# A change to a kernel

A Trainium2 kernel in raw Bass. Each change is traced through the code before it is run; then its result is given, and at the end why.

## The inputs

From the reference program:

~~~python
kernel_name = 'mk_gnn_resnorm_d4_gnn_r8_b8c20f'
~~~

The reference program's inputs, by name, type and shape:

~~~text
x: float32 [6250, 128]
src: int32 [206250]
dst: int32 [206250]
edge_attr_64: float32 [206250, 64]
L0_gnn_W_gat: float32 [128, 128]
L0_gnn_att_src: float32 [4, 32]
L0_gnn_att_dst: float32 [4, 32]
L0_gnn_bias: float32 [128]
L0_gnn_W_skip: float32 [128, 128]
L1_gnn_W_l: float32 [128, 128]
L1_gnn_b_l: float32 [128]
L1_gnn_W_r: float32 [128, 128]
L2_gnn_W1: float32 [128, 32]
L2_gnn_b1: float32 [32]
L2_gnn_W2: float32 [32, 128]
L2_gnn_b2: float32 [128]
L3_gnn_W1: float32 [320, 128]
L3_gnn_b1: float32 [128]
L3_gnn_W2: float32 [128, 128]
L3_gnn_b2: float32 [128]
L3_gnn_Wg: float32 [256, 128]
L3_gnn_bg: float32 [128]
L3_gnn_Wt: float32 [256, 128]
L3_gnn_bt: float32 [128]
L3_gnn_gamma: float32 [128]
L3_gnn_beta: float32 [128]
~~~

## The kernel

This version passes the check below. Parts that the changes do not touch are left out, as marked.

~~~python
from contextlib import ExitStack
import concourse.bass as bass
from concourse import mybir
ALU = mybir.AluOpType
ACT = mybir.ActivationFunctionType
AX = mybir.AxisListType
F32 = mybir.dt.float32
BF16 = mybir.dt.bfloat16
I32 = mybir.dt.int32
P = 128
EPS = 1e-5
BIG = float(2.0 ** 100)
SLOPE = 0.2
NO_NODE = 20000
UNROLL = 32
# ... lines 16 to 21 stand in the diff
FINE = 256
LIN = 7
XW = 132
AW = 133
def gnn(nc, A, out):
    N, DF = A["x"].shape
    E = A["src"].shape[0]
    DE = A["edge_attr_64"].shape[1]
    H, C = A["att_src"].shape
    HID = A["L2_W1"].shape[1]
    G = -(-N // P)
    T = -(-E // P)
    FULL = N // P
    TAIL = N - FULL * P
    STEPS = -(-(T + G - 1) // UNROLL) * UNROLL
    BODIES = STEPS // UNROLL
    CH = STEPS // P
    HI = G
    AC = SUB * HI
# ... lines 41 to 45 left out
    LAST = E - P
# ... lines 47 to 49 left out
    assert AC <= 512 and ASTEPS >= T + SG + 1 and (G - 1) % 3 == 0 and T <= 2048
    def dram(name, shape, dt):
        return nc.dram_tensor(name, shape, dt).ap()
    dst_pad = dram("dst_pad", [TP, P], I32)
    src_pad = dram("src_pad", [TP, P], I32)
    src_steps = dram("src_steps", [P, STEPS], I32)
# ... lines 56 to 61 stand in the diff
    tab_y1 = dram("tab_y1", [G * P, HID], F32)
    tab_y2 = dram("tab_y2", [G * P, HID], F32)
    tab_ps = dram("tab_ps", [G * P, P], F32)
    with ExitStack() as ctx:
        def sb(name, shape, dt=F32):
            return ctx.enter_context(nc.sbuf_tensor(name, shape, dt))
        def sem(name):
            return ctx.enter_context(nc.semaphore(name))
        X = sb("X", [P, G, P])
        ACC = sb("ACC", [P, G, AW])
        region = sb("region", [P, G * (XW + 2 * P)])
        TA = region[:, 0:G * XW].rearrange("p (g c) -> p g c", g=G)
        TB = region[:, G * XW:G * (XW + P)].rearrange("p (g c) -> p g c", g=G)
        TC = region[:, G * (XW + P):].rearrange("p (g c) -> p g c", g=G)
        region16 = region[:].bitcast(BF16)
        parts = region16[:, 0:G * 3 * P]
        acols = region16[:, G * 3 * P:G * 3 * P + 3 * P // SUB * AC].rearrange("p (b c) -> p b c", b=3)
        node_ad = sb("node_ad", [P, G, 2 * H])
        node_as = sb("node_as", [P, G, H])
        node_max = sb("node_max", [P, G, H])
        stat = sb("stat", [P, 4, G])
        count = sb("count", [P, G])
# ... lines 84 to 103 stand in the diff
        cmp = setup[:, 2 * VCH * P:3 * VCH * P]
        dg = setup[:, 3 * VCH * P:4 * VCH * P].rearrange("p (c v) -> p c v", c=VCH)
        first_i = setup[0:1, 4 * VCH * P:4 * VCH * P + T].bitcast(I32)
        first = setup[0:1, 0:T]
        vcol = sb("vcol", [P, 2, VCH])
        sidx = sb("sidx", [P, 5, CH])
# ... lines 110 to 117 stand in the diff
        for room in (ACC[:].rearrange("p g a -> p (g a)").bitcast(BF16), region16):
            LO.append(room[:, 0:4 * P].rearrange("p (k c) -> p k c", k=4))
# ... lines 120 to 138 stand in the diff
        p_self = tc[:, 2 * ACH * P + G * H:2 * ACH * P + 2 * G * H].rearrange("p (g h) -> p g h", g=G)
        flat = got[:].rearrange("p r w -> p (r w)")
        stage = flat[:, 0:LIN * P].rearrange("p (j c) -> p j c", j=LIN)
        xT = flat[:, LIN * P:2 * LIN * P].rearrange("p (j c) -> p j c", j=LIN)
        PS = ctx.enter_context(nc.psum_tensor("PS", [P, 8, 512], F32))
        ps_flat = PS[:].rearrange("p b c -> p (b c)")
        lin_in = ps_flat[:, 0:LIN * P].rearrange("p (j c) -> p j c", j=LIN)
        lin_o = ps_flat[:, 1024:1024 + LIN * 2 * P].rearrange("p (j c) -> p j c", j=LIN)
        s_in = sem("inputs_landed")
# ... lines 148 to 160 left out
        s_steps = sem("step_tables_written")
# ... lines 162 to 164 left out
        s_slot = sem("gather_slot_free")
# ... lines 166 to 174 left out
        s_tabw = sem("table_written")
# ... lines 176 to 189 left out
        class Pass:
            def __init__(self, name):
                self.idx = [sem(f"{name}_indices_landed{i}") for i in range(UNROLL // QUARTER)]
                self.got = [sem(f"{name}_gathered{i}") for i in range(RING)]
                self.d = sem(f"{name}_onehot_ready")
                self.seg = sem(f"{name}_segment_sums_ready")
                self.done = sem(f"{name}_step_done")
        main, fall = Pass("edge"), Pass("fallback")
        s_d, s_seg, s_done = main.d, main.seg, main.done
# ... lines 199 to 202 left out
        s_dT = sem("onehot_transposed")
        s_dTc = sem("onehotT_stored")
        s_ex = sem("expanded")
# ... lines 206 to 219 stand in the diff
        ag16 = sb("ag16", [P, ACH], mybir.dt.int16)
        BATCHES = STEPS // BATCH
        IN_BODY = UNROLL // BATCH
        def free(ap, w):
            return ap.unsqueeze(2).to_broadcast([P, ap.shape[1], w])
        def across(ap, n):
            return ap.unsqueeze(1).to_broadcast([P, n, ap.shape[1]])
        def part_table(w):
            return parts[:, 0:G * 3 * w].rearrange("p (g k c) -> p g k c", g=G, k=3)
        def at_start(i, k, n):
# ... lines 230 to 235 stand in the diff
            for j in range(3):
                group(0, j)
            with eng.Fori(1, (G - 1) // 3) as i:
                for j in range(3):
                    group(i, j)
            group((G - 1) // 3, 0)
        def choose(eng, d, dense, general):
            reg = eng.alloc_register(f"most_edges{d}")
            eng.load([reg], flag_i[0:1, 0:1])
            most = eng.snap(reg, min_val=0, max_val=1 << 24)
# ... lines 246 to 251 left out
        def _(sp):
# ... lines 253 to 257 left out
            for pad, lst, f in ((dst_pad, A["dst"], 0), (src_pad, A["src"], 1)):
                pf = pad.rearrange("t p -> (t p)")
                body = (T - 1) * P
                sp.dma_start(pf[0:body].rearrange("(a b) -> a b", b=P), lst[0:body].rearrange("(a b) -> a b", b=P)).then_inc(s_pad, 16)
                sp.dma_start(pad[T - 1:TP, :], fill[0:TP - T + 1, f, :]).then_inc(s_pad1, 16)
# ... lines 263 to 267 left out
            for n, w in enumerate(("gatT", "skipT", "WlT", "WrT")):
                sp.dma_start(wts[:, n, :], A[w]).then_inc(s_in, 16)
            sp.dma_start(wts[:, 4, 0:HID], A["L2_W1"]).then_inc(s_in, 16)
            sp.dma_start(wts[0:HID, 5, :], A["L2_W2"]).then_inc(s_in, 16)
            sp.dma_start(wts[:, 6, :], A["L3_W1"][0:P]).then_inc(s_in, 16)
            sp.dma_start(wts[:, 7, :], A["L3_W1"][P:2 * P]).then_inc(s_in, 16)
            sp.dma_start(wts[:, 8, :], A["L3_W2"]).then_inc(s_in, 16)
            sp.dma_start(wts[:, 9, :], A["L3_Wg"][0:P]).then_inc(s_in, 16)
# ... lines 276 to 282 stand in the diff
                sp.dma_start(rows[:, n, 0:row.shape[0]], row.partition_broadcast(P)).then_inc(s_in, 16)
            sp.wait_ge(s_tix, 3)
            with nc.allow_non_contiguous_dma(reason="small tables"):
                sp.dma_start(group_steps.rearrange("a (c p) -> p (a c)", p=P), tile_i[:, 0, :]).then_inc(s_steps, 16)
                sp.dma_start(base_steps.rearrange("a (c p) -> p (a c)", p=P), tile_i[:, 2, :]).then_inc(s_steps, 16)
                sp.wait_ge(s_atix, 2)
                sp.dma_start(asteps.rearrange("a (c p) -> p (a c)", p=P), ag16[:, :]).then_inc(s_steps, 16)
# ... lines 290 to 297 stand in the diff
                sp.wait_ge(s_tabr, n)
                sp.dma_start(tab.rearrange("(g p) f -> p g f", p=P), view).then_inc(s_tabw, 16)
            def first_indices(S, p):
                if p:
                    sp.wait_ge(S.done, p * STEPS)
                for r in range(UNROLL // QUARTER):
                    sp.dma_start(idx[:, r * QUARTER:(r + 1) * QUARTER], src_steps[:, r * QUARTER:(r + 1) * QUARTER]).then_inc(S.idx[r], 16)
            def refresh(S, p, i, r):
                sp.wait_ge(S.done, i * UNROLL + (r + 1) * QUARTER)
                at = (i - p * BODIES + 1) * UNROLL + r * QUARTER
                sp.dma_start(idx[:, r * QUARTER:(r + 1) * QUARTER], src_steps[:, bass.ds(at, QUARTER)]).then_inc(S.idx[r], 16)
# ... lines 309 to 326 left out
            def column_body(p, i, peeled, last):
                part = ABODY[p] // (UNROLL // QUARTER)
                at, behind = (part - 1, 1) if p == 0 else (part // 2, 2)
# ... lines 330 to 349 left out
            def dense(d):
                def load(i, j):
                    n = d * G + 3 * i + j
                    if not (isinstance(i, int) and i == 0):
                        sp.wait_ge(s_dmm, n - 2)
                    at = (3 * i + j) * (P // SUB) + 1
                    sp.dma_start(acols[:, j, :].rearrange("p (g c) -> p g c", g=P // SUB), adj[:, bass.ds(at, P // SUB), :]).then_inc(s_aload[j], 16)
                sp.wait_ge(s_parts, d + 1)
                dense_groups(sp, load)
            for d, (tab, view) in enumerate(((tab_x, X[:, :, :]), (tab_y1, Y), (tab_y2, Y))):
                write_table(2 + d, tab, view)
                sp.wait_ge(s_tabw, 16 * (2 + d))
                if d == 0:
# ... lines 363 to 390 stand in the diff
            sp.wait_ge(s_out, 32)
        @block.gpsimd
        def _(pool):
            nc.gpsimd.memset(fill[:, 0, :], NO_NODE).then_inc(s_fill, 1)
            nc.gpsimd.memset(fill[:, 1, :], 0).then_inc(s_fill, 1)
            nc.gpsimd.memset(ident[:], 0.0).then_inc(s_pool, 1)
            exact = dict(allow_small_or_imprecise_dtypes=True)
            nc.gpsimd.iota(iota[:], [[1, P]], base=0, channel_multiplier=0, **exact).then_inc(s_iota, 1)
            nc.gpsimd.iota(iota16[:], [[1, AC]], base=0, channel_multiplier=0, **exact).then_inc(s_iota, 1)
            nc.gpsimd.iota(sidx[:, 0, 0:CH], [[P, CH]], base=0, channel_multiplier=1, **exact).then_inc(s_iota, 1)
            nc.gpsimd.iota(atile[:, 0, :], [[P, ACH]], base=0, channel_multiplier=1, **exact).then_inc(s_iota, 1)
            nc.gpsimd.iota(vcol[:, 0, :], [[SUB * P, VCH]], base=SUB, channel_multiplier=SUB, **exact).then_inc(s_iota, 1)
            nc.gpsimd.iota(srow, [[1, VCH * P]], base=1, channel_multiplier=0, **exact).then_inc(s_iota, 1)
# ... lines 404 to 408 left out
            def tile_gather(cc, index):
                for f, pad in enumerate((dst_pad, src_pad)):
                    if cc >= 2:
                        pool.wait_ge(s_tf, 2 * (cc - 2) + f + 1)
                    nc.gpsimd.indirect_dma_start(
                        out=tile_rows[:, cc % 2, f, :], out_offset=None, in_=pad,
                        in_offset=bass.IndirectOffsetOnAxis(ap=index, axis=0)).then_inc(s_trow[2 * (cc % 2) + f], 16)
# ... lines 416 to 420 left out
            def gathers(S, p, tab, w, written):
                pool.wait_ge(s_tabw, 16 * written)
                def body(i, first):
                    for k in range(UNROLL):
                        r = k // QUARTER
                        if k % QUARTER == 0:
                            pool.wait_ge(S.idx[r], i * 16 + 16)
                        if not (first and p == 0 and k < RING):
                            pool.wait_ge(S.done, i * UNROLL + k - RING + 1)
                        pool.sem_inc(s_slot, 1)
                        nc.gpsimd.indirect_dma_start(
                            out=got[:, k % RING, 0:w], out_offset=None, in_=tab,
                            in_offset=bass.IndirectOffsetOnAxis(ap=idx[:, k:k + 1], axis=0)).then_inc(S.got[k % RING], 16)
                body(p * BODIES, True)
                with pool.Fori(p * BODIES + 1, (p + 1) * BODIES) as i:
                    body(i, False)
            gathers(main, 0, tab_proj, XW, 1)
            gathers(main, 1, tab_proj, XW, 1)
            pool.wait_ge(s_flag, 1)
# ... lines 440 to 446 stand in the diff
            first = p * BODIES
            beside = ABODY[p] if sub else 0
            behind = eng is nc.scalar or (eng is nc.tensor and p == 1)
# ... lines 450 to 455 left out
            def body(i, peeled):
                for k in range(UNROLL):
                    if k % 16 == 0 and loads:
                        loads(i, k // 16)
                    if not behind:
                        adjacency(i, k)
                    for lag, fn in stages:
                        if k >= lag:
                            fn(i, k - lag)
                        elif not peeled:
                            fn(i - 1, k - lag + UNROLL)
                    if behind:
                        adjacency(i, k)
# ... lines 469 to 472 left out
            most = max(lag for lag, _ in stages)
# ... lines 474 to 479 left out
        def group_loader(eng, p, lag, name):
            regs = [eng.alloc_register(f"{name}{k}") for k in range(16)]
            def loads(i, n):
                eng.load(regs, gtab[0:1, bass.ds((i - p * BODIES) * UNROLL + 16 * n + 16 - lag, 16)])
            def group(k):
                return eng.snap(regs[(k + lag) % 16], min_val=0, max_val=G - 1)
            return loads, group, regs
        def small_loader(eng, p, name):
            regs = [eng.alloc_register(f"{name}{k}") for k in range(16)]
            def loads(i, n):
                eng.load(regs, atab[0:1, bass.ds(adjacency_step(p, i, 16 * n) + 16, 16)])
            def group(k):
                return eng.snap(regs[k % 16], min_val=0, max_val=SG)
# ... lines 493 to 498 left out
        LINEARS = (
# ... lines 500 to 511 left out
        def _(pe):
# ... lines 513 to 545 left out
            def segment_sum(S, w, rhs, ready, paired=False):
                base = BODIES if S is main else 0
                def fn(i, k):
                    ready(i, k)
                    if paired:
                        if k % 2 == 0 and not opens(1, i, k, 4):
                            pe.wait_ge(S.done, i * UNROLL + k - 2)
                    elif not opens(base // BODIES, i, k, 2):
                        pe.wait_ge(S.done, i * UNROLL + k - 1)
                    nc.tensor.matmul(sums_bank(k, w, paired), D[:, k % DRING, :], rhs(k), start=True, stop=True).then_inc(S.seg, 1)
                return fn
# ... lines 557 to 583 left out
                def fn(i, kb):
                    b = adjacency_step(p, i, kb)
                    g = small(kb)
                    pe.wait_ge(s_ahot, 2 * b + 2)
                    if not at_start(i, kb, 2):
                        pe.wait_ge(s_acp, b - 1)
                    nc.tensor.matmul(PS[:, bass.ds(((g + 1) & 3) + 2, 1), 0:AC].rearrange("p a c -> p (a c)"), zero16[:], KEY[p][:, kb % 4, :],
                                     start=True, stop=False, skip_group_check=True)
                    nc.tensor.matmul(PS[:, bass.ds((g & 3) + 2, 1), 0:AC].rearrange("p a c -> p (a c)"), LO[p][:, kb % 4, :], KEY[p][:, kb % 4, :],
                                     start=False, stop=False, skip_group_check=True).then_inc(s_amm, 1)
# ... lines 594 to 597 left out
            loads, group, regs = group_loader(pe, 1, 4, "peg")
            def expand_scores(i, k):
                if k % BATCH == 0:
# ... lines 601 to 604 left out
                    for j in range(BATCH):
                        mm = nc.tensor.matmul(PS[:, 1, j * 2 * H:(j + 1) * 2 * H], DT[:, j, :],
# ... lines 607 to 617 left out
            def dense(d, w):
                table = part_table(w)
                pe.wait_ge(s_parts, d + 1)
                def multiply(i, j):
# ... lines 622 to 625 left out
                    for h in range(HI):
                        mm = nc.tensor.matmul(PS[:, j, 0:3 * w], cols[:, :, h], table[:, h, :, :].rearrange("p k c -> p (k c)"),
                                              start=(h == 0), stop=(h == HI - 1))
                    mm.then_inc(s_dmm, 1)
# ... lines 630 to 634 left out
            nc.tensor.transpose(PS[0:1, 0, 0:P], flag[:, 0:1], ident[:]).then_inc(s_flagf, 1)
            pe.wait_ge(s_flag, 1)
            linear_after = {0: (1, 2, 3), 1: (), 2: (4, 5)}
            for d, w in enumerate((P, HID, HID)):
                choose(pe, d, lambda: dense(d, w),
# ... lines 640 to 668 stand in the diff
        def _(act):
            act.sem_inc(s_linX, 1)
            requests = [0]
            def serve(out_, in_, func, scale=1.0):
# ... lines 673 to 675 left out
            def linear(L):
                tab = LINEARS[L][0]
                act.wait_ge(s_linr, L + 1)
                with act.Fori(L * NL, (L + 1) * NL) as i:
                    act.wait_ge(s_linT, i + 1)
                    nc.scalar.copy(stage, tab[:, bass.ds((i - L * NL) * LIN, LIN), 0:P]).then_inc(s_linw, 1)
                    act.wait_ge(s_linT, i + 2)
                    act.wait_ge(s_linY, i + 1)
                    nc.scalar.copy(xT, lin_in).then_inc(s_linX, 1)
# ... lines 685 to 693 left out
            def store_onehotT(i, k):
# ... lines 695 to 707 left out
            def column_copier(p):
                loads, small, regs = small_loader(act, p, f"aca{p}_")
                def fn(i, kb):
                    b = adjacency_step(p, i, kb)
                    g = small(kb)
                    if not at_start(i, kb, 1):
                        act.wait_ge(s_acp, b)
                    act.wait_ge(s_amm, b + 1)
                    if not at_start(i, kb, 6):
                        act.wait_ge(s_adma[(kb - 6) % 8], adjacency_step(p, i, 0) * 2 + 16 * ((kb - 6) // 8 + 1))
                    nc.scalar.copy(astage[:, bass.ds((g + 7) & 7, 1), :].rearrange("p a c -> p (a c)"),
                                   PS[:, bass.ds(((g + 3) & 3) + 2, 1), 0:AC].rearrange("p a c -> p (a c)")).then_inc(s_acp, 1)
# ... lines 720 to 727 left out
            def weights(i, k):
                if k % BATCH == 0:
# ... lines 730 to 734 left out
                    nc.scalar.activation(p4[:, slot], z4[:, slot, 2], ACT.Exp).then_inc(s_p, 1)
# ... lines 736 to 743 left out
            serve(TA[:, :, 0:P], TA[:, :, 0:P], ACT.Tanh)
            norm()
            linear(3)
# ... lines 747 to 763 stand in the diff
            serve(TC, TC, ACT.Tanh)
            norm()
            norm()
        @block.vector
        def _(dve):
            v = nc.vector
            dve.sem_inc(s_linO, 2)
# ... lines 771 to 773 left out
            def link(ins):
                chain[0] += 1
                ins.then_inc(s_chain, 1)
                dve.wait_ge(s_chain, chain[0])
# ... lines 778 to 781 left out
            def linear():
                L = linears[0]
# ... lines 784 to 792 left out
                        ins = v.tensor_tensor(o, o, y, ALU.add) if mode == "add" else v.tensor_copy(o, y)
                        ins.then_inc(s_linO, 2 // len(outs))
                dve.wait_ge(s_linO, 2 * (L + 1) * NL + 2)
            def layernorm(Z, scratch):
# ... lines 797 to 804 left out
                link(v.tensor_tensor(Z, Z, free(stat[:, 3, :], P), ALU.mult))
            def row(n, w=P):
                return across(rows[:, n, 0:w], G)
# ... lines 808 to 813 stand in the diff
                link(v.tensor_scalar(nident[:, h, :], ident[:], -BIG, None, ALU.mult))
            dve.wait_ge(s_dst, 32)
            link(v.tensor_copy(first, first_i))
            dve.sem_inc(s_vrow, 1)
# ... lines 818 to 822 left out
            dve.sem_inc(s_vrow, 1)
# ... lines 824 to 845 left out
            def tile_columns(first_c, chunks, convert, outs):
                lo, hi = 2 * first_c, 2 * (first_c + chunks)
                for n in range(lo, hi + 2):
# ... lines 849 to 854 left out
                    if n >= lo + 2:
                        m = n - 2
                        dve.wait_ge(s_tt, m + 1)
                        at = (m - lo) // 2 * P
                        v.tensor_copy(outs[m % 2][:, at:at + P], PS[:, 2 + m % 2, 0:P]).then_inc(s_tc, 1)
# ... lines 860 to 865 stand in the diff
            def column_or_place(c, b, f):
                if f == 0:
                    return v.tensor_scalar(tile_f[:, b, 0, :], tile_rows[:, b, 0, :], atile[:, 3, c:c + 1], None, ALU.subtract)
                return v.tensor_copy(tile_f[:, b, 1, :], tile_rows[:, b, 1, :])
            tile_columns(CH, ACH, column_or_place, (akey, alo))
# ... lines 871 to 877 left out
            def onehot(S, p):
                def fn(i, k):
                    if k % BATCH == 0:
                        g = i * UNROLL + k
                        if S is main and p == 0:
                            if not at_start(i, k, DRING):
                                dve.wait_ge(s_max, g + BATCH - DRING)
                        elif S is main:
                            if not opens(1, i, k, DRING):
                                dve.wait_ge(S.seg, g - STEPS + BATCH - DRING)
                        elif not at_start(i, k, DRING):
                            dve.wait_ge(S.seg, g + BATCH - DRING)
                        at, slot = (i - p * BODIES) * UNROLL + k, k % DRING
                        v.tensor_tensor(D[:, slot:slot + BATCH, :], across(iota[:], BATCH), free(dloc[:, bass.ds(at, BATCH)], P),
                                        ALU.is_equal).then_inc(S.d, BATCH)
# ... lines 893 to 907 left out
            loads, group, regs = group_loader(dve, 0, 6, "dvg")
# ... lines 909 to 930 left out
                def fn(i, kb):
                    b = adjacency_step(p, i, kb)
                    if kb % 2 == 0 and not at_start(i, kb, 4):
                        dve.wait_ge(s_amm, b - 2)
                    v.tensor_scalar(LO[p][:, kb % 4, :], iota16[:, 0:P], alo[:, bass.ds(b, 1)], None, ALU.is_equal).then_inc(s_ahot, 1)
                    v.tensor_scalar(KEY[p][:, kb % 4, :], iota16[:], akey[:, bass.ds(b, 1)], None, ALU.is_equal).then_inc(s_ahot, 1)
# ... lines 937 to 952 left out
            def add_sums(S, w, group, paired=False):
                def fn(i, k):
                    g = i * UNROLL + k
                    if not paired:
                        dve.wait_ge(S.seg, g + 1 - (STEPS if S is main else 0))
                    elif k % 2 == 0:
                        dve.wait_ge(S.seg, g + 2 - STEPS)
                    if not at_start(i, k, 1):
                        dve.wait_ge(S.done, g)
                    a = ACC[:, bass.ds(group(k), 1), 0:w].rearrange("p a c -> p (a c)")
                    v.tensor_tensor(a, a, sums_bank(k, w, paired), ALU.add).then_inc(S.done, 1)
                return fn
# ... lines 965 to 1023 left out
            def neighbour_sums(d, V, w):
# ... lines 1025 to 1045 left out
                most = dve.alloc_register(f"most_edges{d}")
# ... lines 1047 to 1073 left out
            dve.sem_inc(s_tabr, 1)
            neighbour_sums(2, Y, HID)
            dve.wait_ge(s_tabw, 16 * 4)
# ... lines 1077 to 1080 left out
            link(v.tensor_tensor(TC[:, :, 0:HID], hid, free(dinv[:], HID), ALU.mult))
            linear()
            link(v.tensor_tensor(ta, ta, row(5), ALU.add))
            link(v.scalar_tensor_tensor(out=X[:], in0=ta, scalar=0.0, in1=X[:], op0=ALU.max, op1=ALU.add))
            layernorm(X[:], TC)
# ... lines 1086 to 1102 stand in the diff
            link(v.tensor_tensor(TC, free(count[:], P), row(7), ALU.mult))
            link(v.tensor_tensor(ta, ta, TC, ALU.add))
            link(v.tensor_tensor(ta, ta, free(rcount[:], P), ALU.mult))
            linear()
# ... lines 1107 to 1127 left out
def kernel(**inputs):
# ... lines 1129 to 1132 left out
    arrays, A = {}, {}
# ... lines 1134 to 1137 left out
    for key, a in arrays.items():
        A[key[3:]] = nc.dram_tensor(key, a.shape, mybir.dt.from_np(a.dtype), kind="ExternalInput").ap()
# ... lines 1140 to 1143 left out
~~~

## The check

Each version is built for the chip and then run in the instruction-level simulator with its race detector on. The run must end, and the outputs must be finite and agree with the reference within bounds. A version can fail by a data race, a semaphore race, a deadlock, NaN or inf, wrong values, a read of memory that it has not written, or a refusal by the build. The simulator fills memory that was never written with NaN and refuses most reads of bytes that still belong to an earlier tile.

## Change 1, to the kernel above

~~~diff
--- before.py
+++ after.py
@@ -16,6 +16,9 @@
 RING = 16
 DRING = 16
 BATCH = 4
+SLOTS = 32
+ROWS = 8
+WORK = 9536
 QUARTER = 8
 SUB = 8
 ABODY = (16, 32)
@@ -56,6 +59,7 @@
     group_steps = dram("group_steps", [1, STEPS], I32)
     asteps = dram("asteps", [1, ACH * P], mybir.dt.int16)
     base_steps = dram("base_steps", [1, STEPS], I32)
+    place_rows = dram("place_rows", [STEPS, P], BF16)
     adj = dram("adj", [P, SG + 1, AC], BF16)
     tab_proj = dram("tab_proj", [G * P, XW], F32)
     tab_x = dram("tab_x", [G * P, P], F32)
@@ -84,20 +88,40 @@
         rcount = sb("rcount", [P, G])
         dinv = sb("dinv", [P, G])
         dloc = sb("dloc", [P, STEPS])
-        srcs = sb("srcs", [P, STEPS], I32)
+        srcs = sb("srcs", [P, STEPS + UNROLL], I32)
         gtab = sb("gtab", [1, 16 + STEPS + UNROLL], I32)
         atab = sb("atab", [1, 16 + ACH * P + 32], mybir.dt.int16)
         iota = sb("iota", [P, P])
         ident = sb("ident", [P, P])
-        nident = sb("nident", [P, H, P], BF16)
         iota16 = sb("iota16", [P, AC], mybir.dt.float16)
         flag = sb("flag", [P, 2])
         flag_i = sb("flag_i", [1, 1], I32)
         ones = sb("ones", [P, P])
         wts = sb("wts", [P, 14, P])
         rows = sb("rows", [P, 12, P])
-        fill = sb("fill", [8, 2, P], I32)
-        astage = sb("astage", [P, 8, AC], BF16)
+        work = sb("work", [P, WORK])
+        class Room:
+            def __init__(self, space):
+                self.space, self.at = space, 0
+            def take(self, n, dt=F32):
+                words = n if dt in (F32, I32) else n // 2
+                a = self.space[:, self.at:self.at + words]
+                self.at += words
+                assert self.at <= self.space.shape[1], (self.at, self.space.shape)
+                return a if dt == F32 else a.bitcast(dt)
+        early = Room(work[:])
+        got = early.take(RING * XW).rearrange("p (r w) -> p r w", r=RING)
+        D = early.take(DRING * P).rearrange("p (r c) -> p r c", r=DRING)
+        astage = early.take(8 * AC, BF16).rearrange("p (k c) -> p k c", k=8)
+        nident = early.take(H * P, BF16).rearrange("p (h c) -> p h c", h=H)
+        tile_rows = early.take(4 * P, I32).rearrange("p (a b c) -> p a b c", a=2, b=2)
+        tile_f = early.take(4 * P).rearrange("p (a b c) -> p a b c", a=2, b=2)
+        place16 = early.take(2 * P, BF16).rearrange("p (a c) -> p a c", a=2)
+        fill = early.take(2 * P, I32)[0:8].rearrange("p (a c) -> p a c", a=2)
+        m4 = early.take(4 * H).rearrange("p (k h) -> p k h", k=4)
+        z4 = early.take(6 * BATCH * H).rearrange("p (a b j h) -> p a b j h", a=2, b=3, j=BATCH)
+        p4 = early.take(2 * BATCH * H).rearrange("p (a j h) -> p a j h", a=2, j=BATCH)
+        msg = early.take(4 * AW).rearrange("p (k w) -> p k w", k=4)
         setup = ACC[:].rearrange("p g a -> p (g a)")
         trow = setup[:, 0:VCH * P]
         pos = setup[:, VCH * P:2 * VCH * P]
@@ -110,8 +134,6 @@
         tile_i = sb("tile_i", [P, 3, CH], I32)
         atile = sb("atile", [P, 4, ACH])
         atile_i = sb("atile_i", [P, ACH], I32)
-        tile_rows = sb("tile_rows", [P, 2, 2, P], I32)
-        tile_f = sb("tile_f", [P, 2, 2, P])
         alo = TC.rearrange("p g c -> p (g c)")[:, 0:ACH * P]
         akey = TC.rearrange("p g c -> p (g c)")[:, ACH * P:2 * ACH * P]
         LO, KEY = [], []
@@ -120,19 +142,29 @@
             KEY.append(room[:, 4 * P:4 * P + 4 * AC].rearrange("p (k c) -> p k c", k=4))
         zero16 = sb("zero16", [P, P], BF16)
         idx = sb("idx", [P, UNROLL], I32)
-        got = sb("got", [P, RING, XW])
-        D = sb("D", [P, DRING, P])
-        DT = tile_f[:].rearrange("p a b c -> p (a b) c")
+        DT = tile_f.rearrange("p a b c -> p (a b) c")
         diag = setup[:, 2048:2048 + 4 * H * P].rearrange("p (k h e) -> p k h e", k=4, h=H)
         ND = setup[:, 4096:4096 + 8 * P // 2].bitcast(BF16).rearrange("p (k c) -> p k c", k=8)
-        m4 = sb("m4", [P, 4, H])
-        z4 = sb("z4", [P, 2, 3, BATCH, H])
-        p4 = sb("p4", [P, 2, BATCH, H])
-        msg = sb("msg", [P, 4, AW])
-        ef = sb("ef", [P, 8, DE])
-        efT = sb("efT", [DE, 2, P])
-        pre = sb("pre", [P, 2, P])
-        silu_out = sb("silu_out", [P, 2, P])
+        late = Room(work[:])
+        edge_got = late.take(SLOTS * P).rearrange("p (q j c) -> p q j c", j=BATCH, c=P)
+        ef = late.take(16 * DE).rearrange("p (q j f) -> p q j f", q=4, j=BATCH)
+        silu_out = late.take(4 * BATCH * P)
+        silu_low = late.take(2 * BATCH * P)
+        places = late.take(2 * ROWS * P, BF16).rearrange("p (b j e) -> p b j e", b=2, j=ROWS)
+        spare = Room(region[:, G * P // 2:G * XW])
+        silu_end = spare.take(2 * BATCH * P, BF16).rearrange("p (q j c) -> p q j c", q=2, j=BATCH)
+        efT = spare.take(2 * 2 * P).rearrange("p (q k e) -> p q k e", q=2, k=2)
+        hot = spare.take(16 * P, BF16).rearrange("p (q j c) -> p q j c", q=4, j=BATCH)
+        hotT = spare.take(2 * BATCH * P, BF16).rearrange("p (q j e) -> p q j e", q=2, j=BATCH)
+        def batches(flat_ap, n):
+            return flat_ap.rearrange("p (q j c) -> p q j c", q=n, j=BATCH)
+        def top_half(flat_ap):
+            return flat_ap.bitcast(BF16).rearrange("p (n two) -> p n two", two=2)[:, :, 1]
+        silu_top, low_top = batches(top_half(silu_out), 4), batches(top_half(silu_low), 2)
+        silu_out, silu_low = batches(silu_out, 4), batches(silu_low, 2)
+        dst_top = top_half(region[:, G * XW:G * (XW + P)]).rearrange("p (g c) -> p g c", g=G)
+        dst_mid = top_half(region[:, G * (XW + P):]).rearrange("p (g c) -> p g c", g=G)
+        dst_end = region[:, 0:G * P // 2].bitcast(BF16).rearrange("p (g c) -> p g c", g=G)
         tc = TC.rearrange("p g c -> p (g c)")
         Y = TB.rearrange("p g c -> p (g c)")[:, 0:G * HID].rearrange("p (g c) -> p g c", g=G)
         s0 = tc[:, 2 * ACH * P:2 * ACH * P + G * H].rearrange("p (g h) -> p g h", g=G)
@@ -206,14 +238,26 @@
         s_z = sem("logit_step")
         s_p = sem("weights_ready")
         s_msg = sem("messages_ready")
-        s_ef = [sem(f"edge_features_landed{i}") for i in range(8)]
+        s_ef = [sem(f"edge_features_landed{i}") for i in range(4)]
+        s_egot = [sem(f"edge_rows_gathered{i}") for i in range(SLOTS // BATCH)]
+        s_eidx = sem("edge_indices_ready")
         s_fT = sem("edge_features_transposed")
         s_fTc = sem("edge_featuresT_stored")
+        s_hotT = sem("edge_onehotT_ready")
+        s_sum = sem("edge_linear_ready")
         s_pre = sem("preactivation_ready")
         s_silu = sem("silu_ready")
+        s_low = sem("silu_remainder_ready")
+        s_end = sem("silu_end_ready")
+        s_hot = sem("edge_onehot_ready2")
+        s_eseg = sem("edge_sums_ready")
+        s_add = sem("edge_sums_added")
+        s_places = [sem(f"place_rows_landed{i}") for i in range(2)]
+        s_p16 = sem("place_rows_converted")
+        s_pw = [sem(f"place_rows_written{i}") for i in range(2)]
         s_out = sem("output_written")
         block = ctx.enter_context(nc.Block())
-        NW = 14 + 12
+        NW = 15 + 12
         x_in = A["x"]
         srow = setup[:, 4 * VCH * P + T:5 * VCH * P + T]
         junk = region16[:, 0:2048]
@@ -230,6 +274,29 @@
             return isinstance(i, int) and i == 0 and k < n
         def opens(p, i, k, n):
             return isinstance(i, int) and i == p * BODIES and k < n
+        def early_batch(i, q, n):
+            return isinstance(i, int) and i == 0 and q < n
+        def run_batches(eng, stages, loads=None):
+            most = max(lag for lag, _ in stages)
+            def body(i, peeled):
+                for q in range(IN_BODY):
+                    if loads and q % 4 == 0:
+                        loads(i, q // 4)
+                    for lag, fn in stages:
+                        if q >= lag:
+                            fn(i, q - lag)
+                        elif not peeled:
+                            fn(i - 1, q - lag + IN_BODY)
+            body(0, True)
+            with eng.Fori(1, BODIES) as i:
+                body(i, False)
+            if most and loads:
+                loads(BODIES, 0)
+            for q in range(most):
+                for lag, fn in stages:
+                    if q < lag:
+                        fn(BODIES - 1, q - lag + IN_BODY)
+        EDGE_BANKS = (0, 1, 6, 7)
         def adjacency_step(p, i, kb):
             return p * BODIES * ABODY[0] + (i - p * BODIES) * ABODY[p] + kb
         def dense_groups(eng, group):
@@ -276,7 +343,8 @@
             sp.dma_start(wts[:, 10, :], A["L3_Wt"][0:P]).then_inc(s_in, 16)
             sp.dma_start(wts[:, 11, :], A["L3_Wg"][P:2 * P]).then_inc(s_in, 16)
             sp.dma_start(wts[:, 12, :], A["L3_Wt"][P:2 * P]).then_inc(s_in, 16)
-            sp.dma_start(wts[0:DE, 13, :], A["L3_W1"][2 * P:2 * P + DE]).then_inc(s_in, 16)
+            for h in range(2):
+                sp.dma_start(wts[h * DE:(h + 1) * DE, 13, :], A["L3_W1"][2 * P:2 * P + DE]).then_inc(s_in, 16)
             for n, b in enumerate(("L0_bias", "att_src", "att_dst", "L1_b", "L2_b1", "L2_b2", "L3_b1", "L3_b2",
                                    "L3_bg", "L3_bt", "gamma", "beta")):
                 row = A[b].rearrange("h c -> (h c)") if len(A[b].shape) == 2 else A[b]
@@ -290,8 +358,11 @@
             sp.wait_ge(s_steps, 48)
             sp.dma_start(gtab[:, 16:16 + STEPS], group_steps).then_inc(s_gtab, 16)
             sp.dma_start(atab[:, 16:16 + ACH * P], asteps).then_inc(s_gtab, 16)
+            for c in range(CH):
+                sp.wait_ge(s_p16, c + 1)
+                sp.dma_start(place_rows[c * P:(c + 1) * P, :], place16[:, c % 2, :]).then_inc(s_pw[c % 2], 16)
             sp.wait_ge(s_tc, 2 * CH)
-            sp.dma_start(src_steps, srcs[:, :]).then_inc(s_steps, 16)
+            sp.dma_start(src_steps, srcs[:, 0:STEPS]).then_inc(s_steps, 16)
             sp.wait_ge(s_steps, 64)
             sp.wait_ge(s_gtab, 32)
             def write_table(n, tab, view):
@@ -363,28 +434,34 @@
                     sp.wait_ge(s_flag, 1)
                 choose(sp, d, lambda: dense(d), lambda: refresh_all(fall, d))
             write_table(5, tab_ps, TA[:, :, 0:P])
-            first_indices(main, 2)
+            for b in range(2):
+                sp.wait_ge(s_pw[b], 16 * ((CH + 1 - b) // 2))
+            sp.wait_ge(s_tabw, 16 * 5)
             base_regs = [sp.alloc_register(f"base{k}") for k in range(16)]
-            def features(i, half, first):
-                sp.load(base_regs, base_steps[0:1, bass.ds((i - 2 * BODIES) * UNROLL + 16 * half, 16)])
-                for k in range(16 * half, 16 * half + 16):
-                    base = sp.snap(base_regs[k % 16], min_val=0, max_val=LAST)
-                    if not (first and k < 8):
-                        sp.wait_ge(s_done, i * UNROLL + k - 7)
-                    sp.dma_start(ef[:, k % 8, :], A["edge_attr_64"][bass.ds(base, P), :]).then_inc(s_ef[k % 8], 16)
-                    if k % 8 == 7 and not (first and k == 7):
-                        r = k // 8 - 1
-                        if r < 0:
-                            refresh(main, 2, i - 1, UNROLL // QUARTER - 1)
-                        elif not (isinstance(i, int) and i == 3 * BODIES - 1):
-                            refresh(main, 2, i, r)
-            for half in range(2):
-                features(2 * BODIES, half, True)
-            with sp.Fori(2 * BODIES + 1, 3 * BODIES - 1) as i:
-                for half in range(2):
-                    features(i, half, False)
-            for half in range(2):
-                features(3 * BODIES - 1, half, False)
+            place_list = place_rows.rearrange("s e -> (s e)")
+            def features(i, q):
+                n = i * IN_BODY + q
+                if not early_batch(i, q, 4):
+                    sp.wait_ge(s_fT, n - 3)
+                for j in range(BATCH):
+                    base = sp.snap(base_regs[(q % 4) * BATCH + j], min_val=0, max_val=LAST)
+                    sp.dma_start(ef[:, q % 4, j, :], A["edge_attr_64"][bass.ds(base, P), :]).then_inc(s_ef[q % 4], 16)
+            def place_load(i, q):
+                b = q // 2 % 2
+                if not early_batch(i, q, 4):
+                    sp.wait_ge(s_hotT, i * IN_BODY + q - 2)
+                sp.dma_start(places[:, b].rearrange("p j e -> p (j e)"),
+                             place_list[bass.ds((i * UNROLL + q * BATCH) * P, ROWS * P)].partition_broadcast(P)).then_inc(s_places[b], 16)
+            def edge_inputs(i):
+                for q in range(IN_BODY):
+                    if q % 4 == 0:
+                        sp.load(base_regs, base_steps[0:1, bass.ds(i * UNROLL + q * BATCH, 16)])
+                    if q % 2 == 0:
+                        place_load(i, q)
+                    features(i, q)
+            edge_inputs(0)
+            with sp.Fori(1, BODIES) as i:
+                edge_inputs(i)
             sp.wait_ge(s_tabr, 6)
             sp.dma_start(out[0:FULL * P].rearrange("(g p) f -> p g f", p=P), X[:, 0:FULL, :]).then_inc(s_out, 16)
             sp.dma_start(out[FULL * P:N].unsqueeze(1), X[0:TAIL, FULL:G, :]).then_inc(s_out, 16)
@@ -440,7 +517,21 @@
             for d, (tab, w) in enumerate(((tab_x, P), (tab_y1, HID), (tab_y2, HID))):
                 pool.wait_ge(s_tabw, 16 * (2 + d))
                 choose(pool, d, lambda: pool.sem_inc(s_slot, 1), lambda: gathers(fall, d, tab, w, 2 + d))
-            gathers(main, 2, tab_ps, P, 5)
+            pool.wait_ge(s_tabw, 16 * 5)
+            pool.wait_ge(s_eidx, IN_BODY)
+            def edge_rows(i, first):
+                for q in range(IN_BODY):
+                    if not first:
+                        pool.wait_ge(s_pre, (i - 1) * IN_BODY + q + 1)
+                        pool.wait_ge(s_eidx, i * IN_BODY + q + 1)
+                    pool.sem_inc(s_slot, 1)
+                    for j in range(BATCH):
+                        nc.gpsimd.indirect_dma_start(
+                            out=edge_got[:, q, j, :], out_offset=None, in_=tab_ps,
+                            in_offset=bass.IndirectOffsetOnAxis(ap=idx[:, q * BATCH + j:q * BATCH + j + 1], axis=0)).then_inc(s_egot[q], 16)
+            edge_rows(0, True)
+            with pool.Fori(1, BODIES) as i:
+                edge_rows(i, False)
         def landed(eng, S, i, k):
             eng.wait_ge(S.got[k % RING], i * (16 * UNROLL // RING) + 16 * (k // RING + 1))
         def run_pass(eng, p, stages, loads=None, sub=(), subloads=None):
@@ -640,29 +731,42 @@
                        lambda: run_pass(pe, d, ((0, segment_sum(fall, w, lambda k: got[:, k % RING, 0:w], gathered_ready)),)))
                 for L in linear_after[d]:
                     linear(L)
-            loads, group, regs = group_loader(pe, 2, 1, "pem")
-            def transpose_both(i, k):
-                g = (i - 2 * BODIES) * UNROLL + k
-                pe.wait_ge(s_ef[k % 8], (i - 2 * BODIES) * (16 * UNROLL // 8) + 16 * (k // 8 + 1))
-                if not (isinstance(i, int) and i == 2 * BODIES and k < 2):
-                    pe.wait_ge(s_fTc, g - 1)
-                pe.wait_ge(s_d, i * UNROLL + k + 1)
-                pe.wait_ge(s_dTc, BATCHES + g - 1)
-                nc.tensor.transpose(PS[:, k % 2, 0:P], D[:, k % DRING, :], ident[:]).then_inc(s_dT, 1)
-                nc.tensor.transpose(PS[0:DE, 2 + k % 2, 0:P], ef[:, k % 8, :], ident[:]).then_inc(s_fT, 1)
-            def edge_linear(i, k):
-                g = (i - 2 * BODIES) * UNROLL + k
-                pe.wait_ge(s_dTc, BATCHES + g + 1)
-                pe.wait_ge(s_fTc, g + 1)
-                if not (isinstance(i, int) and i == 2 * BODIES and k < 2):
-                    pe.wait_ge(s_pre, g - 1)
-                o = PS[:, 4 + k % 2, 0:P]
-                nc.tensor.matmul(o, DT[:, k % 2, :], TB[:, bass.ds(group(k), 1), :].rearrange("p a c -> p (a c)"), start=True, stop=False)
-                nc.tensor.matmul(o, efT[:, k % 2, :], wts[0:DE, 13, :], start=False, stop=True).then_inc(s_ex, 1)
-            def silu_ready(i, k):
-                pe.wait_ge(s_silu, (i - 2 * BODIES) * UNROLL + k + 1)
-            run_pass(pe, 2, ((0, transpose_both), (1, edge_linear),
-                             (3, segment_sum(main, P, lambda k: silu_out[:, k % 2, :], silu_ready))), loads)
+            loads, group, regs = group_loader(pe, 0, BATCH, "pem")
+            def transpose_features(i, q):
+                n = i * IN_BODY + q
+                pe.wait_ge(s_ef[q % 4], i * 128 + 64 * (q // 4 + 1))
+                if not early_batch(i, q, 2):
+                    pe.wait_ge(s_fTc, n - 1)
+                for k in range(2):
+                    mm = nc.tensor.transpose(PS[:, 2 + q % 2, k * P:(k + 1) * P], ef[:, q % 4, 2 * k:2 * k + 2, :].rearrange("p j f -> p (j f)"), ident[:])
+                mm.then_inc(s_fT, 1)
+            def edge_linear(i, q):
+                n = i * IN_BODY + q
+                pe.wait_ge(s_fTc, n + 1)
+                pe.wait_ge(s_hotT, n + 1)
+                if not early_batch(i, q, 4):
+                    pe.wait_ge(s_silu, n - 3)
+                for j in range(BATCH):
+                    o, h = PS[:, EDGE_BANKS[q % 4], j * P:(j + 1) * P], j % 2
+                    nc.tensor.matmul(o, efT[h * DE:(h + 1) * DE, q % 2, j // 2, :], wts[h * DE:(h + 1) * DE, 13, :], start=True, stop=False)
+                    g = group(q * BATCH + j)
+                    for part in (dst_top, dst_mid, dst_end):
+                        mm = nc.tensor.matmul(o, hotT[:, q % 2, j, :], part[:, bass.ds(g, 1), :].rearrange("p a c -> p (a c)"),
+                                              start=False, stop=part is dst_end)
+                mm.then_inc(s_sum, 1)
+            def edge_segments(i, q):
+                n = i * IN_BODY + q
+                pe.wait_ge(s_end, n + 1)
+                pe.wait_ge(s_hot, n + 1)
+                if not early_batch(i, q, 2):
+                    pe.wait_ge(s_add, BATCH * (n - 1))
+                for j in range(BATCH):
+                    o = PS[:, 4 + q % 2, j * P:(j + 1) * P]
+                    nc.tensor.matmul(o, hot[:, q % 4, j, :], silu_top[:, q % 4, j, :], start=True, stop=False)
+                    nc.tensor.matmul(o, hot[:, q % 4, j, :], low_top[:, q % 2, j, :], start=False, stop=False)
+                    mm = nc.tensor.matmul(o, hot[:, q % 4, j, :], silu_end[:, q % 2, j, :], start=False, stop=True)
+                mm.then_inc(s_eseg, 1)
+            run_batches(pe, ((0, transpose_features), (1, edge_linear), (3, edge_segments)), loads)
             for L in (6, 7, 8):
                 linear(L)
         @block.scalar
@@ -747,17 +851,19 @@
             linear(4)
             norm()
             linear(5)
-            def store_featuresT(i, k):
-                g = (i - 2 * BODIES) * UNROLL + k
-                act.wait_ge(s_fT, g + 1)
-                act.wait_ge(s_ex, BATCHES + g - 1)
-                nc.scalar.copy(efT[:, k % 2, :], PS[0:DE, 2 + k % 2, 0:P]).then_inc(s_fTc, 1)
-            def silu(i, k):
-                g = (i - 2 * BODIES) * UNROLL + k
-                act.wait_ge(s_pre, g + 1)
-                act.wait_ge(s_seg, STEPS + g - 1)
-                nc.scalar.activation(silu_out[:, k % 2, :], pre[:, k % 2, :], ACT.Silu).then_inc(s_silu, 1)
-            run_pass(act, 2, ((0, store_onehotT), (0, store_featuresT), (2, silu)))
+            def store_features(i, q):
+                n = i * IN_BODY + q
+                act.wait_ge(s_fT, n + 1)
+                if not early_batch(i, q, 2):
+                    act.wait_ge(s_sum, n - 1)
+                nc.scalar.copy(efT[:, q % 2].rearrange("p k e -> p (k e)"), PS[:, 2 + q % 2, 0:2 * P]).then_inc(s_fTc, 1)
+            def silu(i, q):
+                n = i * IN_BODY + q
+                act.wait_ge(s_pre, n + 1)
+                if not early_batch(i, q, 4):
+                    act.wait_ge(s_eseg, n - 3)
+                nc.scalar.activation(silu_out[:, q % 4].rearrange("p j c -> p (j c)"), PS[:, EDGE_BANKS[q % 4], :], ACT.Silu).then_inc(s_silu, 1)
+            run_batches(act, ((0, store_features), (1, silu)))
             for L in (6, 7, 8):
                 linear(L)
             serve(TB, TB, ACT.Sigmoid)
@@ -808,6 +914,7 @@
             v.memset(X[96:P, FULL:G, :], 0.0).then_inc(s_xpad, 1)
             link(v.memset(ones[:], 1.0))
             link(v.memset(gtab[:], 0))
+            link(v.memset(srcs[:, STEPS:STEPS + UNROLL], 0))
             link(v.memset(atab[:], 0))
             dve.wait_ge(s_iota, 7)
             for h in range(H):
@@ -860,6 +967,9 @@
                 dve.wait_ge(s_tc, hi)
             def local_or_source(c, b, f):
                 if f == 0:
+                    if c >= 2:
+                        dve.wait_ge(s_pw[b], 16 * (c // 2))
+                    v.tensor_scalar(place16[:, b, :], tile_rows[:, b, 0, :], sidx[:, 4, c:c + 1], None, ALU.subtract).then_inc(s_p16, 1)
                     return v.tensor_scalar(tile_f[:, b, 0, :], tile_rows[:, b, 0, :], sidx[:, 4, c:c + 1], None, ALU.subtract)
                 return v.tensor_copy(tile_f[:, b, 1, :], tile_rows[:, b, 1, :])
             tile_columns(0, CH, local_or_source, (dloc, srcs))
@@ -1086,17 +1196,54 @@
             linear()
             dve.sem_inc(s_tabr, 1)
             link(v.tensor_tensor(TB, TB, row(6), ALU.add))
+            v.tensor_copy(idx[:], srcs[:, 0:UNROLL]).then_inc(s_eidx, IN_BODY)
             link(v.memset(ACC[:], 0.0))
-            loads, group, regs = group_loader(dve, 2, 4, "dvm")
-            def preactivation(i, k):
-                g = (i - 2 * BODIES) * UNROLL + k
-                dve.wait_ge(s_ex, BATCHES + g + 1)
-                landed(dve, main, i, k)
-                if not (isinstance(i, int) and i == 2 * BODIES and k < 2):
-                    dve.wait_ge(s_silu, g - 1)
-                v.tensor_tensor(pre[:, k % 2, :], got[:, k % RING, 0:P], PS[:, 4 + k % 2, 0:P], ALU.add).then_inc(s_pre, 1)
-            run_pass(dve, 2, ((0, onehot(main, 2)), (2, preactivation), (4, add_sums(main, P, group))), loads)
-            dve.wait_ge(s_done, 3 * STEPS)
+            link(v.tensor_tensor(TC, TB, dst_top, ALU.subtract))
+            dve.wait_ge(s_tabw, 16 * 5)
+            link(v.tensor_tensor(dst_end, TC, dst_mid, ALU.subtract))
+            loads, group, regs = group_loader(dve, 0, 4 * BATCH, "dvm")
+            def onehot_rows(i, q):
+                n, b = i * IN_BODY + q, q // 2 % 2
+                dve.wait_ge(s_places[b], i * 32 + 16 * (q // 4 + 1))
+                if not early_batch(i, q, 2):
+                    dve.wait_ge(s_sum, n - 1)
+                v.tensor_scalar(hotT[:, q % 2].rearrange("p j e -> p (j e)"),
+                                places[:, b, (q % 2) * BATCH:(q % 2 + 1) * BATCH, :].rearrange("p j e -> p (j e)"),
+                                sidx[:, 0, 0:1], None, ALU.is_equal).then_inc(s_hotT, 1)
+            def preactivation(i, q):
+                n = i * IN_BODY + q
+                dve.wait_ge(s_sum, n + 1)
+                dve.wait_ge(s_egot[q], 64 * i + 64)
+                o = PS[:, EDGE_BANKS[q % 4], :]
+                v.tensor_tensor(o, edge_got[:, q].rearrange("p j c -> p (j c)"), o, ALU.add).then_inc(s_pre, 1)
+                v.tensor_copy(idx[:, q * BATCH:(q + 1) * BATCH], srcs[:, bass.ds((i + 1) * UNROLL + q * BATCH, BATCH)]).then_inc(s_eidx, 1)
+            def remainder(i, q):
+                n = i * IN_BODY + q
+                dve.wait_ge(s_silu, n + 1)
+                if not early_batch(i, q, 2):
+                    dve.wait_ge(s_eseg, n - 1)
+                v.tensor_tensor(silu_low[:, q % 2], silu_out[:, q % 4], silu_top[:, q % 4], ALU.subtract).then_inc(s_low, 1)
+            def remainder_end(i, q):
+                dve.wait_ge(s_low, i * IN_BODY + q + 1)
+                v.tensor_tensor(silu_end[:, q % 2], silu_low[:, q % 2], low_top[:, q % 2], ALU.subtract).then_inc(s_end, 1)
+            def edge_onehot(i, q):
+                if not early_batch(i, q, 4):
+                    dve.wait_ge(s_eseg, i * IN_BODY + q - 3)
+                v.tensor_tensor(hot[:, q % 4], across(iota[:], BATCH), free(dloc[:, bass.ds(i * UNROLL + q * BATCH, BATCH)], P),
+                                ALU.is_equal).then_inc(s_hot, 1)
+            def add_step(j):
+                def fn(i, q):
+                    n = i * IN_BODY + q
+                    if j == 0:
+                        dve.wait_ge(s_eseg, n + 1)
+                    if not (j == 0 and early_batch(i, q, 1)):
+                        dve.wait_ge(s_add, BATCH * n + j)
+                    a = ACC[:, bass.ds(group(q * BATCH + j), 1), 0:P].rearrange("p a c -> p (a c)")
+                    v.tensor_tensor(a, a, PS[:, 4 + q % 2, j * P:(j + 1) * P], ALU.add).then_inc(s_add, 1)
+                return fn
+            run_batches(dve, ((4, add_step(0)), (0, onehot_rows), (4, add_step(1)), (1, preactivation), (4, add_step(2)),
+                              (2, remainder), (4, add_step(3)), (2, edge_onehot), (2, remainder_end)), loads)
+            dve.wait_ge(s_add, STEPS)
             link(v.tensor_copy(TC, sums))
             dve.wait_ge(s_tabw, 16 * 5)
             linear()
~~~

### Trace

1. The diff, hunk by hunk:
 - Constants SLOTS, ROWS and WORK are added, plus a DRAM table `place_rows`.
 - `srcs` gains UNROLL columns. `work` of 9536 words holds an `early` and a `late` layout. `spare` lies inside `region`.
 - The edge pass gets new semaphores, and NW goes from 14+12 to 15+12.
 - `run_batches` and `EDGE_BANKS` are new.
 - SP writes `wts` slot 13 twice, stores `place16`, and loads `ef` and `places`.
 - Pool gathers into `edge_got`.
 - PE, ACT and DVE get batch stages over banks 0,1,6,7 (linear), 2,3 (transposes) and 4,5 (segments).
 - DVE zeroes the `srcs` tail, writes `place16`, and splits TB into three bf16 parts.

2. Do the layouts fit? Two DE-row copies fill one 128-row weight slot, so DE=64.
 - Late: 32*128=4096, `ef` 1024 gives 5120, `silu_out` 2048 gives 7168, `silu_low` 1024 gives 8192, `places` 1024 gives 9216, below 9536.
 - Early, with AC=512 as the worst case and H=4: 2112+2048+2048+256+512+512+128+256+16+96+32+532=8548. It fits.
 - `spare` needs 512+512+1024+512=2560 words and has 68G. That requires G>=38, and G is not printed. Growth of SBUF is about 2.5 KB, because the moved tensors leave their own allocations.

3. NW: weights number 4+9 before slot 13, then two loads, 15. The constant matches.

4. Does `place16` get overwritten while its DMA reads it? For c=2, b=0, DVE waits `s_pw[b] >= 16`, the completion of chunk 0. For c=3, it waits on `s_pw[1]` at 16. One DMA is in flight per semaphore. SP waits `s_p16 >= c+1` first. Values above 256 may round in bf16, but offsets 0..127 are exact and a large value cannot round into that range. Could SP be stuck earlier? It passes `s_atix` and `s_steps` 48 first. The increments of `s_atix` are in omitted lines, so this stays unsettled. The final waits are 16*ceil(CH/2) and 16*floor(CH/2), all chunks.

5. Handover from `early` to `late`. SP waits `s_tabw` 80 before `ef` and `places`, and Pool waits the same before `edge_got`. That write follows DVE's `s_tabr` after linear 5, whose `stage` and `xT` lie in `got`. PE starts on `s_ef`, so it inherits the order. `dst_end` overlays TA, which `write_table(5, ...)` reads; DVE waits `s_tabw` 80 before writing it. `hotT` and `hot` are written later still.

6. The idx cycle. `s_eidx` starts at 8, and Pool's first body waits 8. DVE `preactivation(0,0)` waits `s_egot[0]` 64, so the four gathers have landed and read their indices. It rewrites idx columns 0..3 and raises `s_eidx` to 9. Pool at i=1,q=0 waits `s_pre` 1 and `s_eidx` 9. The last body reads `srcs` up to STEPS+31, zeroed by the added memset. `src_steps` takes only 0:STEPS.

7. Input rings.
 - `places`: loads at q=0,2,4,6 alternate b=0,1,0,1, giving 32 per body and semaphore. DVE waits 16 at q=0,1 and 32 at q=4,5 for b=0. The refill at q=4 waits `s_hotT` 2, batches 0 and 1. At i=1,q=0 it waits 6, batches 4 and 5 done. The last load starts at step STEPS-8 and takes 8 rows, inside the table.
 - `ef`: four DMAs make 64, two uses per body make 128, matching `i * 128 + 64 * (q // 4 + 1)`. Refill waits `s_fT` n-3, batch n-4 consumed. Waiting for the full count meets the Trainium skill's DMA rule on shared completion semaphores.

8. PE and PSUM. Each transpose takes [P,128] from two steps' 64 features, so rows h*64.. hold j=2k+h; `efT[h*DE..., j//2]` agrees. Reuse of banks 2,3 waits `s_fTc` n-1. `edge_linear` reuses a bank after `s_silu` n-3, batch n-4. Segment banks wait `s_add` 4(n-1), batch n-2's four adds. Does a start in slice j=1 spoil slice j=0? PSUM (the Trainium skill) says it clears the bits of the bank, not data, and slice 0's group is finished. The K=64 row tiles at 0 and 64 are separated by three full-height matmuls. DVE adds one PSUM input and one SBUF input, which is legal, and writes fp32.

9. Other slots. `efT` waits `s_sum` n-1. `silu_out` (4 slots) waits `s_eseg` n-3, which also implies DVE's remainder read. `silu_low` and `silu_end` (2) wait `s_eseg` n-1. `hot` (4) waits `s_eseg` n-3. `hotT` (2) waits `s_sum` n-1. `remainder_end` waits `s_low`. PE's wait on `s_end` carries `s_low` and `s_silu`.

10. Do the lags deadlock? At DVE trip q, `add_step(0)` needs segments q-4, done in PE trip q-1, which needs `s_end` of q-4, made in DVE trip q-2. `preactivation` q-1 needs linear q-1, PE trip q, which needs `hotT` q-1 and silu q-5. `remainder` q-2 needs silu q-2, ACT trip q-1, which needs the preactivation of DVE trip q-1. Every need points to an earlier instruction. The tail in `run_batches` issues every lagged call that the last body left over exactly once, at most q=4..7.

11. Group registers. DVE lag 16: at q=4 the load starts at step 0 and serves adds of batches 0..3. PE lag 4: at q=0 it starts at step -4, the padded zeros, and batch 0 is served at q=1 from `regs[4..7]`. In the tail, `loads(BODIES, 0)` gives PE steps STEPS-4 onward, and batch 7 reads `regs[0..3]`. DVE gets STEPS-16 onward. Bounds of `gtab` hold.

12. Numbers. `dst_top`, `dst_mid`, `dst_end` split TB by truncation and exact remainders; the same for silu. The sum of three bf16 parts carries about 24 bits. `hotT` compares with `sidx[:, 0, 0:1]`, the iota column; later writes to it would be in omitted lines. The first read of the parts by PE follows `s_hotT`, issued after the linked `dst_end`. Rows outside a group give zero in both one-hots.

13. The end. DVE waits `s_add` STEPS before TC is overwritten, so PE no longer reads `dst_mid`. Linear 6 rewrites `stage` over `edge_got` only after DVE releases it, when all gathers have landed.

14. No fault follows from the printed lines. The riskiest new access is the idx rewrite by DVE beneath Pool's gathers, closed by `dve.wait_ge(s_egot[q], 64 * i + 64)` together with Pool's `s_eidx` wait. Residual risk is in the omitted `s_atix` order, `sidx` reuse, and G. A pass is forecast.

Verdict before the run: it passes the check (chance of passing: 77 in 100).

### Result

The version failed with a data race.

~~~text
PsumBankConflict: PSUM bank conflict (core 0): PE WRITE(PS) and the earlier PE WRITE(PS) both use PSUM bank 0, partitions 0-31, and nothing orders them: the earlier instruction is PE instruction #21185 and engine PE is only synchronized with PE instructions through #21182. PSUM collision: two Tensor Engine matmuls from different row tiles (stationary operands at SBUF partitions 0 and 64, tiling mode 64x128) write the same PSUM bank quadrant (partitions 0-127 and 0-127) without ordering. The PE array runs different row tiles of one tiling mode concurrently; on trn2 this is NRT error 1004 (PSUM_COLLISION) at 4 or more fp32 columns per matmul and silently wrong sums at 1-2 columns.
Prior Instruction I-15485 :  PE Matmult wait:S[edge_onehotT_ready]>=1 out=[dt.float32@PS_set:[[4096, 128], [1, 128]]] in=[dt.float32@wts_set+1664:[[1792, 64], [1, 128]], dt.float32@region_set+3648:[[19012, 64], [1, 128]]] start_tensor_calc=True stop_tensor_calc=False tile_size=(64, 128) tile_position=(0, 0) 
Current Instruction I-15511 :  PE Matmult out=[dt.float32@PS_set+128:[[4096, 128], [1, 128]]] in=[dt.float32@wts_set+116352:[[1792, 64], [1, 128]], dt.float32@region_set+1220416:[[19012, 64], [1, 128]]] start_tensor_calc=True stop_tensor_calc=False tile_size=(64, 128) tile_position=(64, 0) 
~~~

## Trying a fix

Both PE writes are fp32 matmuls of `edge_linear`, batch 0. The prior one reads `wts` at 1664 (13*128) and `region` at 3648 (3136+512, the start of `efT`), so it is j=0 in row tile (0, 0). The current one starts 64 rows lower in both operands and writes `PS_set+128`: j=1, tile (64, 0), same bank 0. The change set this off with `h = j % 2` and its two-step transposes. Step 8 of the trace relied on the three full-height matmuls between them, but issue order through them is no semaphore wait. The repair can put one bank's 64-row matmuls in one row tile. Transposing each step to rows 0 to 63 does that, as the old pass did, without a PE wait per step. No other printed matmul starts at row 64.

~~~diff
--- before.py
+++ after.py
@@ -154,5 +154,5 @@
         spare = Room(region[:, G * P // 2:G * XW])
         silu_end = spare.take(2 * BATCH * P, BF16).rearrange("p (q j c) -> p q j c", q=2, j=BATCH)
-        efT = spare.take(2 * 2 * P).rearrange("p (q k e) -> p q k e", q=2, k=2)
+        efT = spare.take(2 * BATCH * P).rearrange("p (q k e) -> p q k e", q=2, k=BATCH)
         hot = spare.take(16 * P, BF16).rearrange("p (q j c) -> p q j c", q=4, j=BATCH)
         hotT = spare.take(2 * BATCH * P, BF16).rearrange("p (q j e) -> p q j e", q=2, j=BATCH)
@@ -738,6 +738,6 @@
                 if not early_batch(i, q, 2):
                     pe.wait_ge(s_fTc, n - 1)
-                for k in range(2):
-                    mm = nc.tensor.transpose(PS[:, 2 + q % 2, k * P:(k + 1) * P], ef[:, q % 4, 2 * k:2 * k + 2, :].rearrange("p j f -> p (j f)"), ident[:])
+                for j in range(BATCH):
+                    mm = nc.tensor.transpose(PS[0:DE, 2 + q % 2, j * P:(j + 1) * P], ef[:, q % 4, j, :], ident[:])
                 mm.then_inc(s_fT, 1)
             def edge_linear(i, q):
@@ -748,6 +748,6 @@
                     pe.wait_ge(s_silu, n - 3)
                 for j in range(BATCH):
-                    o, h = PS[:, EDGE_BANKS[q % 4], j * P:(j + 1) * P], j % 2
-                    nc.tensor.matmul(o, efT[h * DE:(h + 1) * DE, q % 2, j // 2, :], wts[h * DE:(h + 1) * DE, 13, :], start=True, stop=False)
+                    o = PS[:, EDGE_BANKS[q % 4], j * P:(j + 1) * P]
+                    nc.tensor.matmul(o, efT[0:DE, q % 2, j, :], wts[0:DE, 13, :], start=True, stop=False)
                     g = group(q * BATCH + j)
                     for part in (dst_top, dst_mid, dst_end):
@@ -857,5 +857,5 @@
                 if not early_batch(i, q, 2):
                     act.wait_ge(s_sum, n - 1)
-                nc.scalar.copy(efT[:, q % 2].rearrange("p k e -> p (k e)"), PS[:, 2 + q % 2, 0:2 * P]).then_inc(s_fTc, 1)
+                nc.scalar.copy(efT[0:DE, q % 2].rearrange("p k e -> p (k e)"), PS[0:DE, 2 + q % 2, 0:BATCH * P]).then_inc(s_fTc, 1)
             def silu(i, q):
                 n = i * IN_BODY + q
~~~

Every 64-row matmul now sits in row tile (0, 0), so no bank sees two row tiles. Four transposes fill 512 columns, exactly one bank, and the last still raises `s_fT`, so every count holds. `spare` grows from 2560 to 3072 words; the row step 19012 gives G=49, hence 3332 words. The second load of slot 13 stays, unused, so NW holds. The main risk is a later fault that the stopped run never reached. Chance of passing: 82 in 100.

The patched version passed the check.

The run confirms that the row-tile conflict is gone and that `spare` holds the larger `efT`; the patched version was not run on a chip. It cures the fault, since the 64-row matmuls all use row tile (0, 0), and adds no wait. It gives up packing two steps into one transpose. The second load of `wts` slot 13 is now unused and could go, with `NW` back at 14 + 12.

## Why change 1 failed

The deciding rule is in the message and in the Trainium skill's page on PSUM: different row tiles of one tiling mode may not write one bank and quadrant at once, and software must order them. Before the change, the feature matmul took rows 0 to `DE` for each step, so that matmul used no second row tile.

On a chip the harm is unsettled here: the skill's measured collision is for row tiles of one tiling mode, and these two have full-height matmuls between them. Not run.

The trace in hindsight. Step 8 went wrong. It saw the hazard and closed it with "The K=64 row tiles at 0 and 64 are separated by three full-height matmuls." The matmuls do stand there, but the checker does not take them as an order, and the loop over `j` has no wait inside it. Step 14's "No fault follows from the printed lines" rested on this and is false too. The step's question about cleared bits is a different one and was answered correctly.

Step 2's growth of "about 2.5 KB" was not derived. The message's row of 19012 words is 49*388, so G=49 and AC=392. With H=4 and DE=64, as the trace took them, the removed allocations total 9220 words, against 9536+32 added: 348 words, about 1.4 KB. G=49 also meets the G>=38 that the trace left open. The patched version's larger `efT` stays inside `region` and adds nothing to that growth.

To carry over. When a change splits matmuls of fewer than 128 rows between row tiles, such as K=64 operands at partitions 0 and 64, list the output bank and quadrants of each row tile. Require that two row tiles of one tiling mode share no quadrant of one bank, or, on PE between them, a semaphore wait that proves the earlier matmul complete or an explicit drain, or keep them in one row tile; issue order with full-height matmuls in between does not satisfy this checker.
